# A change to a kernel

A Trainium2 kernel in raw Bass. Each change is traced through the code before it is run; then its result is given, and at the end why.

## The inputs

From the reference program:

~~~python
kernel_name = 'mk_lm_tower_d1_tok_ids4096_r4_dd9431'
~~~

The reference program's inputs, by name, type and shape:

~~~text
x: int32 [2, 2048]
L0_tok_W: float32 [1024, 4100]
L0_tok_b: float32 [1024]
L0_attn_w_qkv: float32 [1536, 1024]
L0_attn_b_qkv: float32 [1536]
L0_attn_w_o: float32 [1024, 1024]
L0_attn_b_o: float32 [1024]
L0_ffn_W_base: float32 [1024, 1024]
L0_ffn_b_base: float32 [1024]
L0_ffn_enc0: float32 [32, 1024]
L0_ffn_enc1: float32 [8, 1024]
L0_ffn_coefs0: float32 [3, 1024, 32]
L0_ffn_coefs1: float32 [3, 1024, 8]
L0_ffn_mask0: bool [3, 1024, 32]
L0_ffn_mask1: bool [3, 1024, 8]
~~~

## The kernel

This version passes the check below. Parts that the changes do not touch are left out, as marked.

~~~python
from contextlib import ExitStack
import numpy as np
import concourse.bass as bass
from concourse import mybir
P = 128
F32 = mybir.dt.float32
F32R = mybir.dt.float32r
BF16 = mybir.dt.bfloat16
I32 = mybir.dt.int32
U8 = mybir.dt.uint8
ALU = mybir.AluOpType
ACT = mybir.ActivationFunctionType
AX = mybir.AxisListType.X
BATCH, SEQ, D, VOCAB, ORDER = 2, 2048, 1024, 1024, 4
HEADS, KV_HEADS, HD = 32, 8, 32
GROUP = HEADS // KV_HEADS
Q_DIM, KV_DIM = HEADS * HD, KV_HEADS * HD
QKV_DIM = Q_DIM + 2 * KV_DIM
EPS = 1e-5
R0, R1, E = 32, 8, 3
R = R0 + R1
SBUF_BYTES = 212832
SCALING = 16.0 / 32.0
DC = D // P
TOKENS = BATCH * SEQ
CT = 512
CHUNKS = TOKENS // CT
TPC = CT // P
QK_TILES = (Q_DIM + KV_DIM) // P
Q_TILES = Q_DIM // P
TILES = TOKENS // P
W_SLOTS = 4
FOUR_EARLY = 2
WR_AT = (SBUF_BYTES - 4 * DC * R - 4 * 7 * P - 4 * 24 * D) // 4
NORM_BEHIND = 3
QT = SEQ // P
QC = SEQ // CT
ALL_HEADS = BATCH * HEADS
GROUPS = ALL_HEADS // GROUP
MASKED = -1e30
K_ROWS, M_ROW = 96, 96
class Steps:
    def __init__(self, eng, sem, base):
        self.eng, self.sem, self.at = eng, sem, base
    def do(self, ins):
        self.at = self.at + 1
        ins.then_inc(self.sem, 1)
        self.eng.wait_ge(self.sem, self.at)
def pass_waits(eng, passed):
    eng.sem_inc(passed, 1)
def stats_at(n):
    return (2, 4, 6, 8) if n == 0 else (0, 2, 4, 6)
def turns_at(n):
    return (6, 8) if n == 0 else (5, 7)
def load_queries(sp, hand, q_hi, q_lo, g, c):
    for r, q in enumerate((q_hi, q_hi, q_lo)):
        rows = q[g * P:(g + 1) * P, c * CT:(c + 1) * CT]
        sp.dma_start(hand.qs[c][r * HD:(r + 1) * HD].bitcast(F32), rows.rearrange("(h d) t -> d h t", d=HD)
                     ).then_inc(hand.q_loaded[c], 16)
def load_keys(sp, dst, strips, g, c, loaded):
    for r, k in enumerate(strips):
        sp.dma_start(dst[r * HD:(r + 1) * HD, c * CT:(c + 1) * CT].bitcast(F32),
                     k[g * HD:(g + 1) * HD, c * CT:(c + 1) * CT]).then_inc(loaded[c], 16)
class Handover:
    def __init__(self, nc, ctx):
        sb = lambda n, s, d: ctx.enter_context(nc.sbuf_tensor(n, s, d))
        sem = lambda n: ctx.enter_context(nc.semaphore(n))
        self.ident = sb("ident", [P, P], F32)
        with ExitStack() as of_b:
            held = lambda n, s, d: of_b.enter_context(nc.sbuf_tensor(n, s, d))
            self.consts_in, self.masks = held("consts_in", [P, 3, P], F32), held("masks", [P, 6, P], BF16)
        with ExitStack() as of_c:
            held = lambda n, s, d: of_c.enter_context(nc.sbuf_tensor(n, s, d))
# ... lines 74 to 77 left out
        with ExitStack() as of_a:
            held = lambda n, s, d: of_a.enter_context(nc.sbuf_tensor(n, s, d))
            self.hbuf = held("hbuf", [P, 2, TPC, D], F32)
        with ExitStack() as of_b:
            held = lambda n, s, d: of_b.enter_context(nc.sbuf_tensor(n, s, d))
            self.qs = [held(f"qs{c}", [P, GROUP, CT], F32R) for c in range(2)]
            self.k_max, self.k_score = held("k_max", [P, SEQ], F32R), held("k_score", [P, SEQ], F32R)
        with ExitStack() as of_prep:
            held = lambda n, s, d: of_prep.enter_context(nc.sbuf_tensor(n, s, d))
            held("below_prep", [P, 6 * D], F32)
            self.cf, self.mkf = held("cf", [P, DC, E, R], F32), held("mkf", [P, DC, E, R], F32)
        with ExitStack() as of_c:
            held = lambda n, s, d: of_c.enter_context(nc.sbuf_tensor(n, s, d))
# ... lines 91 to 94 left out
        with ExitStack() as early:
            held = lambda n, s, d: early.enter_context(nc.sbuf_tensor(n, s, d))
# ... lines 97 to 111 left out
def part_a(nc, hand, x_ctx, tables, tok_b, w_qkv_t, b_qk, b_v, rope, h_dram, q_hi, q_lo, k_hi, k_lo, v_dram, ident_in,
           mask_qk, mask_kq, coefs, mask, fourier_t):
    with ExitStack() as ctx:
        sb = lambda n, s, d: ctx.enter_context(nc.sbuf_tensor(n, s, d))
        sem = lambda n: ctx.enter_context(nc.semaphore(n))
# ... lines 117 to 141 left out
        tr_ps = ctx.enter_context(nc.psum_tensor("tr_ps", [P, 2, DC, P], F32))
        qk_ps = ctx.enter_context(nc.psum_tensor("qk_ps", [P, 2, CT], F32))
        v_ps = ctx.enter_context(nc.psum_tensor("v_ps", [P, 2, 512], F32))
# ... lines 145 to 162 left out
        LAST = CHUNKS - 1
# ... lines 164 to 175 left out
            def store_h(m, t):
                sp.wait_ge(h_ready, m * TPC + t + 1)
                sp.dma_start(h_dram[m * CT + t * P:m * CT + (t + 1) * P, :], hbuf[:, m % 2, t, :]
                             ).then_inc(h_stored[t], 16)
            def store_rotated(n, f):
                sp.wait_ge(rlo_done, n * QK_TILES + f + 1)
                b, cols = n // QC, slice((n % QC) * CT, (n % QC + 1) * CT)
                hi, lo, row = (q_hi, q_lo, b * Q_DIM + f * P) if f < Q_TILES else \
                    (k_hi, k_lo, b * KV_DIM + (f - Q_TILES) * P)
                for dst, src in ((hi, rot_hi), (lo, rot_lo)):
                    sp.dma_start(dst[row:row + P, cols], src[:, f % 2, :].bitcast(F32)).then_inc(rot_stored[f % 2], 16)
            def store_v(n, t):
                sp.wait_ge(v_done, n * TPC + t + 1)
                sp.dma_start(v_dram[n // QC, :, (n % QC) * TPC + t, :], vt[:, t, :]).then_inc(v_stored[t], 16)
# ... lines 190 to 226 left out
            def gather(m, t, k):
                if k == 0 and m == 1:
                    pool.wait_ge(w_lo_done, DC)
                if k == 0 and m >= 2:
                    pool.wait_ge(tr_ready, (m - 2) * TPC + t + 1)
                if m + k > 0:
                    pool.wait_ge(gathered[t], 16 * (m * ORDER + k))
                pass_waits(pool, pool_passed)
                j = t * ORDER + k
                nc.gpsimd.indirect_dma_start(
                    hbuf[:, m % 2, t, :], None, tables[k], bass.IndirectOffsetOnAxis(ap=idx[:, m, j:j + 1], axis=0),
                    compute_op=ALU.bypass if k == 0 else ALU.add).then_inc(gathered[t], 16)
# ... lines 239 to 256 left out
        def _(act):
# ... lines 258 to 261 left out
            def deviation(m, t):
                act.wait_ge(var_ready, m * TPC + t + 1)
                nc.scalar.activation(std[:], var[:], ACT.Sqrt).then_inc(std_ready, 1)
            def normalise(m, t):
                act.wait_ge(norm_ready, m * TPC + t + 1)
                act.wait_ge(h_stored[t], 16 * (m + 1))
                h = hbuf[:, m % 2, t, :]
                nc.scalar.activation(h, h, ACT.Identity, scale=rstd[:, t:t + 1], bias=shift[:, t:t + 1]
                                     ).then_inc(xn_ready, 1)
            def x_high(m, t):
                if m > 0 and t < 2:
                    act.wait_ge(qk_ready, m * QK_TILES)
                if m > 0 and t >= 2:
                    act.wait_ge(v_ready, (m - 1) * TPC + t + 1)
                act.wait_ge(tr_ready, m * TPC + t + 1)
                nc.scalar.copy(x_hi[:, :, t * P:(t + 1) * P], tr_ps[:, t % 2]).then_inc(x_hi_done, 1)
            def add_bias(n, f):
                at = n * QK_TILES + f
                act.wait_ge(qk_ready, at + 1)
                if at >= 2:
                    act.wait_ge(rot_done, at - 1)
                nc.scalar.activation(qf[:, f % 2, :], qk_ps[:, f % 2, :], ACT.Identity,
                                     bias=bqk[:, f:f + 1]).then_inc(qf_done, 1)
            def rot_high(n, f):
                at = n * QK_TILES + f
                act.wait_ge(rot_done, at + 1)
                if at >= 2:
                    act.wait_ge(rot_stored[f % 2], 32 * (at // 2))
                nc.scalar.copy(rot_hi[:, f % 2, :], qrot[:, f % 2, :]).then_inc(rhi_done, 1)
            for t in range(0, TPC, 2):
# ... lines 292 to 317 left out
        def _(dve):
# ... lines 319 to 323 left out
            LN_STEPS, ROT_STEPS = 4, 3
            def layer_norm(m, t):
# ... lines 326 to 328 left out
                dve.wait_ge(gathered[t], 16 * ORDER * (m + 1))
                nc.vector.tensor_tensor(h, h, tokb[:], ALU.add).then_inc(h_ready, 1)
                dve.wait_ge(h_ready, at + 1)
                step.do(nc.vector.bn_stats(stats[:, 0, :], h[:, 0:512]))
                step.do(nc.vector.bn_stats(stats[:, 1, :], h[:, 512:1024]))
                pass_waits(dve, dve_passed)
                step.do(nc.vector.bn_aggr(mv[:], stats[:].rearrange("p a s -> p (a s)")))
                nc.vector.tensor_scalar(var[:], mv[:, 1:2], EPS, None, ALU.add).then_inc(var_ready, 1)
                dve.wait_ge(std_ready, at + 1)
                if at >= TPC:
# ... lines 339 to 343 left out
            def x_low(m, t):
                dve.wait_ge(x_hi_done, m * TPC + t + 1)
                sl = slice(t * P, (t + 1) * P)
                nc.vector.tensor_tensor(x_lo[:, :, sl], tr_ps[:, t % 2], x_hi[:, :, sl].bitcast(F32),
                                        ALU.subtract).then_inc(x_lo_done, 1)
            swap = [i ^ 1 for i in range(32)]
            def rotate(n, f):
                at = n * QK_TILES + f
                step = Steps(dve, rot_step, at * ROT_STEPS)
                s = f % 2
                dve.wait_ge(qf_done, at + 1)
                if f == 0:
                    dve.wait_ge(tab_loaded, 16 * (n + 1))
                pass_waits(dve, dve_passed)
                step.do(nc.vector.stream_shuffle(qsw[:, s, :], qf[:, s, :], swap))
                step.do(nc.vector.tensor_tensor(qsw[:, s, :], qsw[:, s, :], tab[:, 1, :], ALU.mult))
                step.do(nc.vector.tensor_tensor(qrot[:, s, :], qf[:, s, :], tab[:, 0, :], ALU.mult))
                nc.vector.tensor_tensor(qrot[:, s, :], qrot[:, s, :], qsw[:, s, :], ALU.add).then_inc(rot_done, 1)
            def rot_low(n, f):
                dve.wait_ge(rhi_done, n * QK_TILES + f + 1)
                nc.vector.tensor_tensor(rot_lo[:, f % 2, :], qrot[:, f % 2, :], rot_hi[:, f % 2, :].bitcast(F32),
                                        ALU.subtract).then_inc(rlo_done, 1)
            def values(n, t):
                dve.wait_ge(v_ready, n * TPC + t + 1)
                if n > 0:
                    dve.wait_ge(v_stored[t], 16 * n)
                nc.vector.tensor_tensor(vt[:, t], v_ps[:, t % 2, 0:KV_DIM], bv[:], ALU.add).then_inc(v_done, 1)
            for t in range(0, TPC, 2):
                layer_norm(0, t)
# ... lines 373 to 395 left out
        def _(pe):
            pe.wait_ge(consts, 64)
            def transpose(m, t):
                at = m * TPC + t
                pe.wait_ge(xn_ready, at + 1)
                if at >= 2:
                    pe.wait_ge(x_lo_done, at - 1)
                for c in range(DC):
                    mm = nc.tensor.transpose(tr_ps[:, t % 2, c, :], hbuf[:, m % 2, t, c * P:(c + 1) * P],
                                             ident[:])
                mm.then_inc(tr_ready, 1)
            def queries_keys(n, f):
                at = n * QK_TILES + f
# ... lines 409 to 412 left out
                for c in range(DC):
                    w = (w_hi[:, c, f * P:(f + 1) * P], w_lo[:, c, f * P:(f + 1) * P])
                    x = (x_hi[:, c, :], x_lo[:, c, :])
                    for k, (a, b) in enumerate(((0, 0), (0, 1), (1, 0))):
                        mm = nc.tensor.matmul(qk_ps[:, f % 2, :], w[a], x[b], start=(c == 0 and k == 0),
                                              stop=(c == DC - 1 and k == 2))
                mm.then_inc(qk_ready, 1)
            def values(n, t):
                at = n * TPC + t
                pe.wait_ge(x_lo_done, at + 1)
                if at >= 2:
                    pe.wait_ge(v_done, at - 1)
                for c in range(DC):
                    w = (w_hi[:, c, Q_DIM + KV_DIM:], w_lo[:, c, Q_DIM + KV_DIM:])
                    x = (x_hi[:, c, t * P:(t + 1) * P], x_lo[:, c, t * P:(t + 1) * P])
                    for k, (a, b) in enumerate(((0, 0), (1, 0), (0, 1))):
                        mm = nc.tensor.matmul(v_ps[:, t % 2, 0:KV_DIM], x[b], w[a], start=(c == 0 and k == 0),
                                              stop=(c == DC - 1 and k == 2))
                mm.then_inc(v_ready, 1)
            transpose(0, 0)
            transpose(0, 1)
# ... lines 434 to 450 left out
def score_steps():
    return [(c, i) for c in range(QH) for i in [c] + list(range(c))]
def max_units():
    heads_of = lambda diagonal, t: GROUP // (t + 1) if diagonal and t < 2 else 1
    return [(c, kc, t, range(h, h + heads_of(kc == c, t))) for c in range(QC) for kc in range(c + 1)
            for t in range(TPC) for h in range(0, GROUP, heads_of(kc == c, t))]
def masked_late(unit):
    c, kc, t, heads = unit
    return kc == c and len(heads) == 1
QW = CT // 2
QH = SEQ // QW
STEPS, MAXES = score_steps(), max_units()
NS, NM = len(STEPS), len(MAXES)
FIRST_OF = [min(s for s, (c, _) in enumerate(STEPS) if c == k) for k in range(QH)]
LAST_OF = [max(s for s, (c, _) in enumerate(STEPS) if c == k) for k in range(QH)]
LAST_OF_ROWS = [LAST_OF[2 * k + 1] for k in range(QC)]
FIRST_OF_ROWS = [FIRST_OF[2 * k] for k in range(QC)]
K_LAST = [max(s for s, (_, i) in enumerate(STEPS) if i // 2 == k) for k in range(QC)]
K_FIRST = [min(s for s, (_, i) in enumerate(STEPS) if i // 2 == k) for k in range(QC)]
SLOTS, SUM_SLOTS = 8, 4
SCORE_SLOTS, MAX_BANKS = 2, 3
LAG = 3
def sum_sets():
    sets = []
    for c in range(QH):
        if c % 2 == 0:
            sets.append((FIRST_OF[c],))
        rest = range(FIRST_OF[c] + 1 - c % 2, LAST_OF[c] + 1)
        sets += [(k, k + 1) for k in rest[::2]]
    return sets
SETS = sum_sets()
SET_OF = [j for j, steps in enumerate(SETS) for s in steps]
DIRECT = [len(SETS) - k for k in (8, 6, 4, 2, 1)]
def unsummed(g, j):
    return g == GROUPS - 1 and j in DIRECT
def sums_made(g, j):
    return g * len(SETS) + sum(not unsummed(g, k) for k in range(j + 1))
LEAD, FIRST_LEAD = 18, 14
TURN_AFTER = 5
FOUR_AT, FOUR_EVERY, DELTA_AT, DELTA_EVERY = 8, 2, 50, 1
W_O_GROUP, DEN_GROUP, DEN_PARTS = 2, 11, 8
DEN_COLS = SEQ * HEADS // P // DEN_PARTS
W_IN, EARLY_W1 = 3, 3
def max_entries():
    ends = [max(n for n, u in enumerate(MAXES) if u[0] == c) for c in range(QC)]
    entries = []
    for n in range(NM):
        for c in range(QC - 1):
            if n == ends[c] + 1 + TURN_AFTER:
                entries.append((n * (NS - 1) // NM, "turn", c))
        entries.append((n * (NS - 1) // NM, "max", n))
    return entries + [(NS - 1, "turn", QC - 1)]
ENTRIES = max_entries()
NE = len(ENTRIES)
AT_STEP = [[n for n, e in enumerate(ENTRIES) if e[0] == k] for k in range(NS)]
TURN_OF = [[n for n, e in enumerate(ENTRIES) if e[1:] == ("turn", c)][0] for c in range(QC)]
K_MAX_LAST = [max(n for n, e in enumerate(ENTRIES) if e[1] == "max" and MAXES[e[2]][1] == k) for k in range(QC)]
LAST_MAX = [max(n for n, u in enumerate(MAXES) if u[0] == c) for c in range(QC)]
def entries_in(s, first, last):
    lead = lambda k: min(FIRST_LEAD + k + k // 3, k + LEAD) if first else k + LEAD
    return [(k // NS, n) for k in range(lead(s), lead(s + 1)) if k < NS or not last for n in AT_STEP[k % NS]]
def load_attended(sp, hand, o_dram, recip_dram, t):
    b, s, cols = t // QT, t % 2, slice((t % QT) * P, (t % QT + 1) * P)
    part = o_dram[b * Q_DIM:(b + 1) * Q_DIM, cols]
    sp.dma_start(hand.o_in[:, s, 0], part.rearrange("(c p) t -> p c t", p=P)).then_inc(hand.o_loaded[s], 16)
    by_head = recip_dram[b * HEADS:(b + 1) * HEADS, cols].rearrange("(c j) t -> j c t", j=P // HD)
    for j in range(P // HD):
        sp.dma_start(hand.o_in[j * HD:(j + 1) * HD, s, 1], by_head[j:j + 1].broadcast_to([HD, DC, P])
                     ).then_inc(hand.o_loaded[s], 16)
def part_b(nc, hand, w0_hi, w0_lo, q_hi, q_lo, k_hi, k_lo, v_dram, o_dram, den_dram, recip_dram, w_o_t, w_base_t,
           w1_dram, enc, fourier_t):
    with ExitStack() as ctx:
        sb = lambda n, s, d: ctx.enter_context(nc.sbuf_tensor(n, s, d))
        sem = lambda n: ctx.enter_context(nc.semaphore(n))
        hand.qs = hand.qs + [sb(f"qs{c}", [P, GROUP, CT], F32R) for c in range(2, QC)]
        qs, k_max, k_score, ident, masks = hand.qs, hand.k_max, hand.k_score, hand.ident, hand.masks
        vs = sb("vs", [P, QT, HD], F32)
        ones = sb("ones", [P, HD], F32)
        mpart = sb("mpart", [P, GROUP * TPC, QC], F32)
        mcol = sb("mcol", [P, GROUP * TPC], F32)
        m_hi = sb("m_hi", [GROUP * TPC, P], F32R)
        m_lo = sb("m_lo", [GROUP * TPC, P], F32R)
        w_raw = sb("w_raw", [P, D], F32)
        den = w_raw[:, 0:SEQ * HEADS // P]
        with ExitStack() as early:
            held = lambda n, rows, d: early.enter_context(nc.sbuf_tensor(n, [rows, D], d))
            enc_sb, tw = held("enc_sb", R, F32), held("tw", R, F32)
            enc_lo, tw_lo = held("enc_lo", R, F32R), held("tw_lo", R, F32R)
            enc3, tw3 = held("enc3", 3 * R, F32R), held("tw3", 3 * R, F32R)
        probs = sb("probs", [P, SLOTS, 2, GROUP, QW], F32)
        sums = sb("sums", [P, SUM_SLOTS, GROUP, QW], F32)
        od_sb = sb("od_sb", [P, 2, 2, QW], F32)
        ident_m, mqk = masks[:, 0, :], masks[:, 5, :]
        mkq = masks[:, 1:2, :].broadcast_to([P, 2, P])
        st_ps = ctx.enter_context(nc.psum_tensor("st_ps", [P, SCORE_SLOTS, GROUP, QW], F32))
        mx_ps = ctx.enter_context(nc.psum_tensor("mx_ps", [P, MAX_BANKS, CT], F32))
        od_ps = ctx.enter_context(nc.psum_tensor("od_ps", [P, 2, QW], F32))
        slot_ps = [st_ps[:, k].rearrange("p h q -> p (h q)") for k in range(SCORE_SLOTS)]
        q_loaded, k_max_loaded, stored, four_in = hand.q_loaded, hand.k_max_loaded, hand.stored, hand.four_in
        k_score_loaded = [sem(f"k_score_loaded{c}") for c in range(QC)]
        v_loaded = [sem(f"v_loaded{c}") for c in range(QC)]
        ones_done, k_ones_done = sem("ones_done"), sem("k_ones_done")
        enc_in, base_in = sem("enc_in"), [sem(f"base_in{c}") for c in range(DC)]
        enc_hi_done, enc_lo_done, enc_rows = sem("enc_hi_done"), sem("enc_lo_done"), sem("enc_rows")
        tw_ready, tw_done, tw_hi_done = sem("tw_ready"), sem("tw_done"), sem("tw_hi_done")
        tw_lo_done, tw_rows = sem("tw_lo_done"), sem("tw_rows")
        delta_ready, delta_taken = sem("delta_ready"), sem("delta_taken")
        w1_ready, w1_stored = sem("w1_ready"), sem("w1_stored")
        w_raw_in, w0_hi_done, w0_lo_done = sem("w_raw_in"), sem("w0_hi_done"), sem("w0_lo_done")
        den_loaded, den_inverted = sem("den_loaded"), sem("den_inverted")
        max_ready, max_done, max_all = sem("max_ready"), sem("max_done"), sem("max_all")
        m_hi_done, m_rows = sem("m_hi_done"), sem("m_rows")
        st_ready, exp_done = sem("st_ready"), sem("exp_done")
        sum_step, sum_done, batch_done = sem("sum_step"), sem("sum_done"), sem("batch_done")
        od_copied = sem("od_copied")
        LOAD, STORE = 3 * 16, 2 * 16
        block = ctx.enter_context(nc.Block())
        def groups(group):
            for g in range(GROUPS):
                group(g, g == 0, g == GROUPS - 1)
        @block.sync
        def _(sp):
            def load_q(g, c):
                load_queries(sp, hand, q_hi, q_lo, g, c)
            def load_k(dst, g, c, loaded):
                load_keys(sp, dst, (k_hi, k_lo, k_hi), g, c, loaded)
            def load_v(g, c):
                b, h = g // KV_HEADS, g % KV_HEADS
                sp.dma_start(vs[:, c * TPC:(c + 1) * TPC, :],
                             v_dram[b, :, c * TPC:(c + 1) * TPC, h * HD:(h + 1) * HD]).then_inc(v_loaded[c], 16)
            def store(g, c):
                sp.wait_ge(od_copied, g * QH + c + 1)
                sp.dma_start(o_dram[g * P:(g + 1) * P, c * QW:(c + 1) * QW], od_sb[:, c % 2, 0, :]
                             ).then_inc(stored[c % 2], 16)
                sp.dma_start(den_dram[g * GROUP:(g + 1) * GROUP, c * QW:(c + 1) * QW], od_sb[0:P:HD, c % 2, 1, :]
                             ).then_inc(stored[c % 2], 16)
            def send_rows(g, c):
                sp.wait_ge(m_hi_done, g * QC + c + 1)
                for r, m in enumerate((m_hi, m_lo)):
                    if r == 1:
                        sp.wait_ge(max_done, g * NE + TURN_OF[c] + 1)
                    sp.dma_start(qs[c][M_ROW + r:M_ROW + r + 1].bitcast(F32).rearrange("a h (t p) -> a (h t) p", p=P),
                                 m[:].bitcast(F32)).then_inc(m_rows, 16)
            def load_base(c):
                sp.dma_start(hand.base[:, c, :], w_base_t[c * P:(c + 1) * P, :]).then_inc(base_in[c], 16)
            def output_weight(g):
                c = g - W_O_GROUP
                if c == 0:
                    sp.wait_ge(w1_stored, 16 * DC)
                if 0 < c < DC:
                    sp.wait_ge(w0_lo_done, 2 * c)
                if 0 <= c < DC:
                    sp.dma_start(w_raw[:], w_o_t[c * P:(c + 1) * P, :]).then_inc(w_raw_in, 16)
            def first_reciprocals(g):
                parts = lambda a: a[0:HEADS].rearrange("h (a t) -> (h a) t", a=P // HEADS)
                if g == DEN_GROUP:
                    sp.wait_ge(w0_lo_done, 2 * DC)
                    for s in range(2):
                        sp.wait_ge(stored[s], STORE * (GROUPS // BATCH) * QH // 2)
                    sp.dma_start(den, parts(den_dram)).then_inc(den_loaded, 16)
                if g == DEN_GROUP + 2:
                    sp.wait_ge(den_inverted, DEN_PARTS)
                    sp.dma_start(parts(recip_dram), den).then_inc(hand.recip_stored, 16)
                if g == GROUPS - 1:
                    sp.wait_ge(hand.recip_stored, 16)
            def group(g, first, last):
                output_weight(g)
                first_reciprocals(g)
                def after_scores(s):
                    sp.wait_ge(st_ready, 2 * (g * NS + s + 1))
                def next_q(c):
                    if not last:
                        after_scores(LAST_OF_ROWS[c])
                        load_q(g + 1, c)
                    elif c < 2:
                        after_scores(LAST_OF_ROWS[c])
                        load_attended(sp, hand, o_dram, recip_dram, c)
                def next_k_max(c):
                    if not last:
                        sp.wait_ge(max_ready, g * NE + K_MAX_LAST[c] + 1)
                        load_k(k_max, g + 1, c, k_max_loaded)
                    elif c % 2 == 1:
                        sp.wait_ge(max_ready, g * NE + max(K_MAX_LAST[c - 1:c + 1]) + 1)
                        sp.dma_start(hand.w_in[c // 2][:], w1_dram[c // 2 * P:(c // 2 + 1) * P, :]
                                     ).then_inc(hand.w1_loaded[c // 2], 16)
                def next_k_score(c):
                    if not last:
                        after_scores(K_LAST[c])
                        load_k(k_score, g + 1, c, k_score_loaded)
                def next_v(c):
                    if not last:
                        sp.wait_ge(batch_done, g * NS + K_LAST[c] + 1)
                        load_v(g + 1, c)
                next_q(0)
                if not first:
                    store(g - 1, QH - 1)
                store(g, 0)
                send_rows(g, 2)
                next_k_max(0)
                store(g, 1)
                store(g, 2)
                next_q(1)
                next_k_max(1)
                store(g, 3)
                next_k_max(2)
                next_k_max(3)
                send_rows(g, 3)
                store(g, 4)
                next_q(2)
                if not last:
                    send_rows(g + 1, 0)
                store(g, 5)
                if not last:
                    send_rows(g + 1, 1)
                next_k_score(0)
                store(g, 6)
                next_k_score(1)
                next_v(0)
                next_k_score(2)
                next_v(1)
                next_q(3)
                next_k_score(3)
                next_v(2)
                next_v(3)
            def rows_sent(dst, row, src, sent):
                sp.dma_start(dst[row:row + R].bitcast(F32), src[0:R].bitcast(F32)).then_inc(sent, 16)
# ... lines 677 to 707 left out
        def _(pool):
# ... lines 709 to 726 left out
            step = Steps(pool, sum_step, 0)
            def probs_of(g, s, k, lo):
                return probs[:, (g * NS + s) % SLOTS, k, :, lo:QW]
            def exp_waited(g, s, k):
                pool.wait_ge(exp_done, 2 * (g * NS + s) + k + 1)
            def set_sum(g, j):
                q = sums_made(g, j) - 1
# ... lines 734 to 738 left out
                if len(wide) == 1:
                    exp_waited(g, diagonal[0], 1)
                    nc.gpsimd.tensor_tensor(at[:, :, P:QW], probs_of(g, diagonal[0], 0, P),
                                            probs_of(g, diagonal[0], 1, P), ALU.add).then_inc(sum_done, 1)
                    return
                exp_waited(g, *wide[1])
# ... lines 745 to 747 left out
                if diagonal:
                    lo, last = P, (diagonal[0], 1)
                else:
                    lo, last = 0, wide[3]
                exp_waited(g, *last)
                nc.gpsimd.tensor_tensor(at[:, :, lo:QW], at[:, :, lo:QW], probs_of(g, *last, lo), ALU.add
                                        ).then_inc(sum_done, 1)
            summed = [(g, j) for g in range(GROUPS) for j in range(len(SETS)) if not unsummed(g, j)]
            last_use = [g * NS + SETS[j][-1] for g, j in summed]
            for g in range(GROUPS):
                for j in range(len(SETS)):
                    if not unsummed(g, j):
                        set_sum(g, j)
        @block.scalar
        def _(act):
            def exps(g, s, half):
                c, i = STEPS[s]
                n, lo = g * NS + s, P if i == c and half == 1 else 0
                act.wait_ge(st_ready, 2 * n + half + 1)
                if half == 0 and n >= SLOTS:
                    g_old, s_old = divmod(n - SLOTS, NS)
                    act.wait_ge(batch_done, n - SLOTS + 1)
                    if not unsummed(g_old, SET_OF[s_old]):
                        act.wait_ge(sum_done, sums_made(g_old, SET_OF[s_old]))
                nc.scalar.activation(probs[:, n % SLOTS, half, :, lo:QW], st_ps[:, half, :, lo:QW], ACT.Exp,
                                     scale=float(HD) ** -0.5).then_inc(exp_done, 1)
            def take(g, c):
                act.wait_ge(batch_done, g * NS + LAST_OF[c] + 1)
                if g * QH + c >= 2:
                    act.wait_ge(stored[c % 2], STORE * (g * (QH // 2) + c // 2))
                nc.scalar.copy(od_sb[:, c % 2], od_ps[:]).then_inc(od_copied, 1)
            def weight_high(c, n):
                cols = slice(n * 512, (n + 1) * 512)
                act.wait_ge(w_raw_in, 16 * (c + 1))
                nc.scalar.copy(w0_hi[:, c, cols], w_raw[:, cols]).then_inc(w0_hi_done, 1)
            def group(g, first, last):
                for s in range(NS):
                    k = s - LAG - 1
                    if k % NS in LAST_OF and not (first and k < 0):
                        take(g if k >= 0 else g - 1, LAST_OF.index(k % NS))
                    for half in range(2):
                        exps(g, s, half)
                    if 0 <= g - W_O_GROUP < DC and s in (8, 10):
                        weight_high(g - W_O_GROUP, (8, 10).index(s))
            act.wait_ge(enc_in, 16)
            nc.scalar.copy(enc3[0:R], enc_sb[:]).then_inc(enc_hi_done, 1)
            act.wait_ge(tw_ready, DC)
            nc.scalar.activation(tw3[0:R], slot_ps[0][0:R, :], ACT.Identity, scale=SCALING).then_inc(tw_hi_done, 1)
            nc.scalar.activation(tw[:], slot_ps[0][0:R, :], ACT.Identity, scale=SCALING).then_inc(tw_done, 1)
            for c in range(DC):
                act.wait_ge(delta_ready, c + 1)
                nc.scalar.copy(hand.four[c][:], slot_ps[(c + 1) % 2]).then_inc(delta_taken, 1)
            groups(group)
            take(GROUPS - 1, QH - 1)
        @block.vector
        def _(dve):
            nc.vector.memset(ones[:], 1.0).then_inc(ones_done, 1)
            dve.wait_ge(hand.masks_done, 3)
            def row_max(g, n, unit):
                c, kc, t, heads = MAXES[unit]
                e, w = g * NE + n, CT if kc < c else (t + 1) * P
                rows = slice(heads[0] * TPC + t, heads[-1] * TPC + t + 1, TPC)
                scored = mx_ps[:, e % MAX_BANKS, 0:len(heads) * w].rearrange("p (h w) -> p h w", w=w)
                dve.wait_ge(max_ready, e + 1)
                if unit - 1 in LAST_MAX or (unit == 0 and g > 0):
                    dve.wait_ge(max_all, g * QC + c)
                if masked_late(MAXES[unit]):
                    over = masks[:, 5 - t:6].rearrange("p b w -> p (b w)")
                    nc.vector.tensor_tensor_reduce(scored[:, 0], scored[:, 0], over, 1.0, MASKED, ALU.add, ALU.max, mpart[:, rows, kc]).then_inc(max_done, 1)
                else:
                    nc.vector.tensor_reduce(mpart[:, rows, kc], scored, AX, ALU.max).then_inc(max_done, 1)
                if unit in LAST_MAX:
                    dve.wait_ge(max_done, e + 1)
                    nc.vector.tensor_reduce(mcol[:], mpart[:, :, 0:c + 1], AX, ALU.max).then_inc(max_all, 1)
            def maxima_rows(g, n, c):
                e = g * NE + n
                mt_ps = mx_ps[0:GROUP * TPC, e % MAX_BANKS, 0:P]
                dve.wait_ge(max_ready, e + 1)
                if g * QC + c > 0:
                    dve.wait_ge(m_rows, 32 * (g * QC + c))
                nc.vector.tensor_scalar(m_hi[:], mt_ps, -1.0, None, ALU.mult).then_inc(m_hi_done, 1)
                dve.wait_ge(m_hi_done, g * QC + c + 1)
                nc.vector.scalar_tensor_tensor(m_lo[:], mt_ps, -1.0, m_hi[:].bitcast(F32),
                                               ALU.mult, ALU.subtract).then_inc(max_done, 1)
            def take(g, n):
                _, what, which = ENTRIES[n]
                if what == "max":
                    row_max(g, n, which)
                else:
                    maxima_rows(g, n, which)
            def weight_low(c, n):
                cols = slice(n * 512, (n + 1) * 512)
                dve.wait_ge(w0_hi_done, 2 * c + n + 1)
                nc.vector.tensor_tensor(w0_lo[:, c, cols], w_raw[:, cols], w0_hi[:, c, cols].bitcast(F32), ALU.subtract
                                        ).then_inc(w0_lo_done, 1)
            def group(g, first, last):
                for s in range(NS):
                    for more, n in entries_in(s, first, last):
                        take(g + more, n)
                    if 0 <= g - W_O_GROUP < DC and s in (12, 14):
                        weight_low(g - W_O_GROUP, (12, 14).index(s))
                    if g == DEN_GROUP + 1 and s % 4 == 3 and s // 4 < DEN_PARTS:
                        part = den[:, s // 4 * DEN_COLS:(s // 4 + 1) * DEN_COLS]
                        dve.wait_ge(den_loaded, 16)
                        nc.vector.reciprocal(part, part).then_inc(den_inverted, 1)
            for k in range(FIRST_LEAD):
                for n in AT_STEP[k]:
                    take(0, n)
            groups(group)
        @block.tensor
        def _(pe):
            pe.wait_ge(hand.masks_done, 3)
            def row_scores(g, e, unit):
                c, kc, t, heads = MAXES[unit]
                if t == 0 and heads[0] == 0 and kc == 0:
                    pe.wait_ge(q_loaded[c], LOAD * (g + 1))
# ... lines 864 to 871 left out
                if diagonal and not late:
                    over = mqk.rearrange("p (h w) -> p h w", h=1).broadcast_to([P, many, P])
                    mm = nc.tensor.matmul(out[:, :, w - P:w], ident_m, over, start=False, stop=True)
                mm.then_inc(max_ready, 1)
            def turn(g, e, c):
                pe.wait_ge(max_all, g * QC + c + 1)
                nc.tensor.transpose(mx_ps[0:GROUP * TPC, e % MAX_BANKS, 0:P], mcol[:], ident[:]).then_inc(max_ready, 1)
            def give(g, n):
                _, what, which = ENTRIES[n]
                e = g * NE + n
                if e >= MAX_BANKS:
                    pe.wait_ge(max_done, e - (MAX_BANKS - 1))
                if what == "max":
                    row_scores(g, e, which)
                else:
                    turn(g, e, which)
            def scores(g, s, half):
                c, i = STEPS[s]
                n, kt, diagonal = g * NS + s, 2 * i + half, i == c
                lo = P if diagonal and half == 1 else 0
                if s in FIRST_OF_ROWS and half == 0:
                    pe.wait_ge(m_rows, 32 * (g * QC + FIRST_OF_ROWS.index(s) + 1))
                if s in K_FIRST and half == 0:
                    pe.wait_ge(k_score_loaded[i // 2], LOAD * (g + 1))
                if n > 0:
                    pe.wait_ge(exp_done, 2 * n + half - 1)
                elif half == 0:
                    pe.wait_ge(delta_taken, DC)
                    pe.wait_ge(k_ones_done, 1)
                    pe.wait_ge(ones_done, 1)
                at = c % 2 * QW
                for h in range(0, GROUP, 2):
                    out = st_ps[:, half, h:h + 2, :]
                    mm = nc.tensor.matmul(out[:, :, lo:QW], k_score[0:M_ROW + 2, kt * P:(kt + 1) * P],
                                          qs[c // 2][0:M_ROW + 2, h:h + 2, at + lo:at + QW], start=True,
                                          stop=not diagonal)
                    if diagonal:
                        mm = nc.tensor.matmul(out[:, :, lo:lo + P], ident_m, mkq, start=False, stop=True)
                mm.then_inc(st_ready, 1)
            def values(g, s):
                c, i = STEPS[s]
                n = g * NS + s
                if s in K_FIRST:
                    pe.wait_ge(v_loaded[i // 2], 16 * (g + 1))
                if s in FIRST_OF and g * QH + c > 0:
                    pe.wait_ge(od_copied, g * QH + c)
                for k in range(2):
                    lo = P if i == c and k == 1 else 0
                    for h in range(GROUP):
                        mm = nc.tensor.matmul(od_ps[h * HD:(h + 1) * HD, 0, lo:QW], vs[:, 2 * i + k, :],
                                              probs[:, n % SLOTS, k, h, lo:QW], start=s in FIRST_OF and k == 0,
                                              stop=False)
                return mm
            def denominators(g, s):
                c, i = STEPS[s]
                n, j = g * NS + s, SET_OF[s]
# ... lines 928 to 938 left out
            def straight(g, s):
                c, i = STEPS[s]
                n = g * NS + s
                for k in range(2):
                    lo = P if i == c and k == 1 else 0
                    for h in range(GROUP):
                        mm = nc.tensor.matmul(od_ps[h * HD:(h + 1) * HD, 1, lo:QW], ones[:],
                                              probs[:, n % SLOTS, k, h, lo:QW], start=False, stop=s in LAST_OF and k == 1)
                return mm
            def products(g, s):
                mm = values(g, s)
                if unsummed(g, SET_OF[s]):
                    mm = straight(g, s)
                elif s == SETS[SET_OF[s]][-1]:
                    mm = denominators(g, s)
                mm.then_inc(batch_done, 1)
            def batch(g, s):
                if s >= 0:
                    products(g, s)
                elif g > 0:
                    products(g - 1, s + NS)
            def group(g, first, last):
                for s in range(NS):
                    entries = entries_in(s, first, last)
                    ends = min(2, len(entries) // 2)
                    for more, n in entries[:ends]:
                        give(g + more, n)
                    scores(g, s, 0)
                    for more, n in entries[ends:len(entries) - ends]:
                        give(g + more, n)
                    scores(g, s, 1)
                    for more, n in entries[len(entries) - ends:]:
                        give(g + more, n)
                    batch(g, s - LAG)
            def fourier(c):
                if c == 0:
                    pe.wait_ge(hand.prep, 4)
                pe.wait_ge(four_in[c], 16)
                for n in range(2):
                    mm = nc.tensor.matmul(slot_ps[0][0:R, n * 512:(n + 1) * 512], hand.wr[:, c, :],
                                          hand.four[c][:, n * 512:(n + 1) * 512], start=(c == 0), stop=(c == DC - 1))
                mm.then_inc(tw_ready, 1)
            def delta(c):
                if c == 0:
                    pe.wait_ge(enc_rows, 32)
                    pe.wait_ge(tw_rows, 32)
                if c >= 2:
                    pe.wait_ge(delta_taken, c - 1)
                for n in range(2):
                    mm = nc.tensor.matmul(slot_ps[(c + 1) % 2][:, n * 512:(n + 1) * 512], enc3[:, c * P:(c + 1) * P],
                                          tw3[:, n * 512:(n + 1) * 512], start=True, stop=True)
                mm.then_inc(delta_ready, 1)
            upfront = [n for k in range(FIRST_LEAD) for n in AT_STEP[k]]
            for j, n in enumerate(upfront):
# ... lines 993 to 998 left out
            for s in range(NS - LAG, NS):
                pe.wait_ge(exp_done, 2 * ((GROUPS - 1) * NS + s + 1))
                batch(GROUPS - 1, s)
def part_c(nc, hand, w0_hi, w0_lo, o_dram, den_dram, recip_dram, h_dram, w1_dram, b_o, b_base, out):
    with ExitStack() as ctx:
        sb = lambda n, s, d: ctx.enter_context(nc.sbuf_tensor(n, s, d))
        sem = lambda n: ctx.enter_context(nc.semaphore(n))
# ... lines 1006 to 1016 left out
        t2_ps = ctx.enter_context(nc.psum_tensor("t2_ps", [P, DC, P], F32))
        o_ps = ctx.enter_context(nc.psum_tensor("oc_ps", [P, D], F32))
        f_ps = ctx.enter_context(nc.psum_tensor("f_ps", [P, D], F32))
        second_ps = ctx.enter_context(nc.psum_tensor("second_ps", [P, D], F32))
# ... lines 1021 to 1023 left out
        B_STORES = 2 * 16 * GROUPS * QH // 2
# ... lines 1025 to 1034 left out
        O_LOAD = 16 * (1 + P // HD)
        block = ctx.enter_context(nc.Block())
        @block.sync
        def _(sp):
            def load_o(t):
                if t == QT:
                    sp.wait_ge(recip_stored, 32)
                load_attended(sp, hand, o_dram, recip_dram, t)
            def load_h(t):
                sp.dma_start(h_in[:, t % 2, :], h_dram[t * P:(t + 1) * P, :]).then_inc(h_loaded[t % 2], 16)
            def load_w1(c):
                if c >= W_IN:
                    sp.wait_ge(w_lo_done, c - W_IN + 1)
                sp.dma_start(w_in[c % W_IN][:], w1_dram[c * P:(c + 1) * P, :]).then_inc(w1_loaded[c % W_IN], 16)
            load_h(0)
            sp.dma_start(bo[:], b_o.rearrange("(a d) -> a d", a=1).broadcast_to([P, D])).then_inc(bo_in, 16)
            load_w1(2)
            load_h(1)
            sp.dma_start(bb[:], b_base.rearrange("(a d) -> a d", a=1).broadcast_to([P, D])).then_inc(bb_in, 16)
            for c in range(W_IN, 6):
                load_w1(c)
# ... lines 1056 to 1078 left out
        def _(pool):
            pool.wait_ge(bo_in, 16)
            for t in range(TILES):
                pool.wait_ge(h_loaded[t % 2], 16 * (t // 2 + 1))
                nc.gpsimd.tensor_tensor(h_in[:, t % 2, :], h_in[:, t % 2, :], bo[:], ALU.add).then_inc(hb_done, 1)
                if t == 0:
                    pool.wait_ge(bb_in, 16)
                pool.wait_ge(xn_ready, t + 1)
                nc.gpsimd.tensor_tensor(h1[:, t % 2, :], h1[:, t % 2, :], bb[:], ALU.add).then_inc(h1b_done, 1)
        @block.scalar
        def _(act):
            def a_high(t):
                act.wait_ge(a_ready, t + 1)
                if t >= 1:
                    act.wait_ge(o_ready, t)
                nc.scalar.copy(a_hi[:], a_f[:]).then_inc(a_hi_done, 1)
            def x_high(t):
                act.wait_ge(t2_ready, t + 1)
                if t >= 1:
                    act.wait_ge(f_ready, t)
                nc.scalar.copy(x_hi[:], t2_ps[:]).then_inc(x_hi_done, 1)
            def weight_high(c):
                act.wait_ge(w1_loaded[c % W_IN], 16 * (c // W_IN + 1))
                nc.scalar.copy(w1_hi[:, c, :], w_in[c % W_IN][:]).then_inc(w_hi_done, 1)
            a_high(0)
# ... lines 1104 to 1106 left out
            for t in range(TILES):
                act.wait_ge(var_ready, t + 1)
                nc.scalar.activation(std[:], var[:], ACT.Sqrt).then_inc(std_ready, 1)
                if t == 0:
# ... lines 1111 to 1116 left out
        def _(dve):
            LN_STEPS = 4
            def weight_low(c):
                dve.wait_ge(w_hi_done, c + 1)
                nc.vector.tensor_tensor(w1_lo[:, c, :], w_in[c % W_IN][:], w1_hi[:, c, :].bitcast(F32), ALU.subtract
                                        ).then_inc(w_lo_done, 1)
            def attended(t):
                dve.wait_ge(o_loaded[t % 2], O_LOAD * (t // 2 + 1))
                if t >= 1:
                    dve.wait_ge(a_lo_done, t)
                nc.vector.tensor_tensor(a_f[:], o_in[:, t % 2, 0], o_in[:, t % 2, 1], ALU.mult).then_inc(a_ready, 1)
            def a_low(t):
                dve.wait_ge(a_hi_done, t + 1)
                nc.vector.tensor_tensor(a_lo[:], a_f[:], a_hi[:].bitcast(F32), ALU.subtract).then_inc(a_lo_done, 1)
            def normalised(t):
# ... lines 1132 to 1136 left out
                else:
                    dve.wait_ge(stored[s], B_STORES)
                nc.vector.tensor_tensor(h1[:, s, :], out_ps(t)[:], h_in[:, s, :], ALU.add).then_inc(h1_done, 1)
                dve.wait_ge(h1_done, t + 1)
                st = Steps(dve, ln_step, t * LN_STEPS)
# ... lines 1142 to 1144 left out
                st.do(nc.vector.bn_aggr(mv[:], stats[:].rearrange("p a s -> p (a s)")))
                nc.vector.tensor_scalar(var[:], mv[:, 1:2], EPS, None, ALU.add).then_inc(var_ready, 1)
                dve.wait_ge(std_ready, t + 1)
                st.do(nc.vector.reciprocal(rstd[:], std[:]))
# ... lines 1149 to 1152 left out
            def finished(t):
                dve.wait_ge(f_ready, t + 1)
                dve.wait_ge(h1b_done, t + 1)
                nc.vector.tensor_tensor(h1[:, t % 2, :], f_ps[:], h1[:, t % 2, :], ALU.add).then_inc(out_done, 1)
            def x_low(t):
                dve.wait_ge(x_hi_done, t + 1)
                nc.vector.tensor_tensor(x_lo[:], t2_ps[:], x_hi[:].bitcast(F32), ALU.subtract).then_inc(x_lo_done, 1)
# ... lines 1160 to 1182 left out
            def product(into, x, l):
                for c in range(DC):
                    for k, (a, b) in enumerate(((0, 0), (0, 1), (1, 0))):
                        for n in range(2):
                            mm = nc.tensor.matmul(into[:, n * 512:(n + 1) * 512], x[a][:, c, :],
                                                  (w_hi, w_lo)[b][l][:, c, n * 512:(n + 1) * 512],
                                                  start=(c == 0 and k == 0), stop=(c == DC - 1 and k == 2))
                return mm
            def attention_out(t):
                pe.wait_ge(a_lo_done, t + 1)
                if t >= 2:
                    pe.wait_ge(h1_done, t)
                product(out_ps(t), (a_hi, a_lo), 0).then_inc(o_ready, 1)
            def turn_x(t):
                pe.wait_ge(xn_ready, t + 1)
                if t >= 1:
                    pe.wait_ge(x_lo_done, t)
                for c in range(DC):
                    mm = nc.tensor.transpose(t2_ps[:, c, :], xn[:, c * P:(c + 1) * P], ident[:])
                mm.then_inc(t2_ready, 1)
            def last_layer(t):
                pe.wait_ge(x_lo_done, t + 1)
                if t >= 1:
                    pe.wait_ge(out_done, t)
                product(f_ps, (x_hi, x_lo), 1).then_inc(f_ready, 1)
# ... lines 1208 to 1218 left out
def build(nc, x_ctx, t0, t1, t2, t3, tok_b, w_qkv_t, b_qk, b_v, w_o_t, b_o, w_base_t, b_base, enc, coefs, mask,
          rope, fourier_t, ident, mask_qk, mask_kq, out):
    scratch = lambda n, s, d: nc.dram_tensor(n, s, d, kind="Internal").ap()
# ... lines 1222 to 1231 left out
    with ExitStack() as ctx:
# ... lines 1233 to 1235 left out
        w0_hi, w0_lo = (ctx.enter_context(nc.sbuf_tensor(n, [P, DC, D], F32R)) for n in ("w0_hi", "w0_lo"))
# ... lines 1237 to 1239 left out
def rope_table():
    inv = (1.0 / np.float32(10000.0) ** (np.arange(0, HD, 2, dtype=np.float32) / np.float32(HD))).astype(np.float32)
    ang = np.arange(SEQ, dtype=np.float32)[:, None] * inv[None, :]
    cos, sin = np.cos(ang).T, np.sin(ang).T
    cos = np.repeat(cos, 2, axis=0)
    sin = np.stack([-sin, sin], axis=1).reshape(HD, SEQ)
    tab = np.tile(np.stack([cos, sin], axis=1), (P // HD, 1, 1))
    tab = tab.reshape(P, 2, QC, CT).transpose(2, 0, 1, 3)
    return np.ascontiguousarray(np.concatenate([tab] * BATCH)).astype(np.float32)
def fourier_matrix_t():
    n = D
    o = np.arange(n)
    rows = np.zeros((n, n))
    rows[0] = 1.0 / np.sqrt(n)
    f = np.arange(1, (n - 1) // 2 + 1)
    ang = 2.0 * np.pi * ((f[:, None] * o[None, :]) % n) / n
    rows[1:2 * len(f):2] = np.sqrt(2.0 / n) * np.cos(ang)
    rows[2:2 * len(f) + 1:2] = np.sqrt(2.0 / n) * np.sin(ang)
    rows[n - 1] = np.where(o % 2 == 0, 1.0, -1.0) / np.sqrt(n)
    return rows.astype(np.float32)
def kernel(**inputs):
# ... lines 1261 to 1291 left out
    for name, value in arrays.items():
        value = np.ascontiguousarray(value)
        maps[f"in_{name}"] = value
        args.append(nc.dram_tensor(f"in_{name}", value.shape, mybir.dt.from_np(value.dtype), kind="ExternalInput").ap())
    args.append(nc.dram_tensor("out_dram", (TOKENS, D), F32, kind="ExternalOutput").ap())
# ... lines 1297 to 1300 left out
~~~

## The check

Each version is built for the chip and then run in the instruction-level simulator with its race detector on. The run must end, and the outputs must be finite and agree with the reference within bounds. A version can fail by a data race, a semaphore race, a deadlock, NaN or inf, wrong values, a read of memory that it has not written, or a refusal by the build. The simulator fills memory that was never written with NaN and refuses most reads of bytes that still belong to an earlier tile.

## Change 1, to the kernel above

~~~diff
--- before.py
+++ after.py
@@ -541,7 +541,7 @@
         sums = sb("sums", [P, SUM_SLOTS, GROUP, QW], F32)
         od_sb = sb("od_sb", [P, 2, 2, QW], F32)
         ident_m, mqk = masks[:, 0, :], masks[:, 5, :]
-        mkq = masks[:, 1:2, :].broadcast_to([P, 2, P])
+        mkq = masks[:, 1:2, :].broadcast_to([P, GROUP, P])
         st_ps = ctx.enter_context(nc.psum_tensor("st_ps", [P, SCORE_SLOTS, GROUP, QW], F32))
         mx_ps = ctx.enter_context(nc.psum_tensor("mx_ps", [P, MAX_BANKS, CT], F32))
         od_ps = ctx.enter_context(nc.psum_tensor("od_ps", [P, 2, QW], F32))
@@ -560,7 +560,7 @@
         den_loaded, den_inverted = sem("den_loaded"), sem("den_inverted")
         max_ready, max_done, max_all = sem("max_ready"), sem("max_done"), sem("max_all")
         m_hi_done, m_rows = sem("m_hi_done"), sem("m_rows")
-        st_ready, exp_done = sem("st_ready"), sem("exp_done")
+        st_ready, st_masked, exp_done = sem("st_ready"), sem("st_masked"), sem("exp_done")
         sum_step, sum_done, batch_done = sem("sum_step"), sem("sum_done"), sem("batch_done")
         od_copied = sem("od_copied")
         LOAD, STORE = 3 * 16, 2 * 16
@@ -763,7 +763,10 @@
             def exps(g, s, half):
                 c, i = STEPS[s]
                 n, lo = g * NS + s, P if i == c and half == 1 else 0
-                act.wait_ge(st_ready, 2 * n + half + 1)
+                if i == c:
+                    act.wait_ge(st_masked, 2 * (g * QH + c) + half + 1)
+                else:
+                    act.wait_ge(st_ready, 2 * n + half + 1)
                 if half == 0 and n >= SLOTS:
                     g_old, s_old = divmod(n - SLOTS, NS)
                     act.wait_ge(batch_done, n - SLOTS + 1)
@@ -835,6 +838,11 @@
                     row_max(g, n, which)
                 else:
                     maxima_rows(g, n, which)
+            def mask_scores(g, s, half):
+                lo = half * P
+                at = st_ps[:, half, :, lo:lo + P]
+                dve.wait_ge(st_ready, 2 * (g * NS + s) + half + 1)
+                nc.vector.tensor_tensor(at, at, mkq, ALU.add).then_inc(st_masked, 1)
             def weight_low(c, n):
                 cols = slice(n * 512, (n + 1) * 512)
                 dve.wait_ge(w0_hi_done, 2 * c + n + 1)
@@ -842,7 +850,14 @@
                                         ).then_inc(w0_lo_done, 1)
             def group(g, first, last):
                 for s in range(NS):
-                    for more, n in entries_in(s, first, last):
+                    entries = entries_in(s, first, last)
+                    ends, diagonal = min(2, len(entries) // 2), STEPS[s][0] == STEPS[s][1]
+                    for half, part in enumerate((entries[:ends], entries[ends:len(entries) - ends])):
+                        for more, n in part:
+                            take(g + more, n)
+                        if diagonal:
+                            mask_scores(g, s, half)
+                    for more, n in entries[len(entries) - ends:]:
                         take(g + more, n)
                     if 0 <= g - W_O_GROUP < DC and s in (12, 14):
                         weight_low(g - W_O_GROUP, (12, 14).index(s))
@@ -904,9 +919,7 @@
                     out = st_ps[:, half, h:h + 2, :]
                     mm = nc.tensor.matmul(out[:, :, lo:QW], k_score[0:M_ROW + 2, kt * P:(kt + 1) * P],
                                           qs[c // 2][0:M_ROW + 2, h:h + 2, at + lo:at + QW], start=True,
-                                          stop=not diagonal)
-                    if diagonal:
-                        mm = nc.tensor.matmul(out[:, :, lo:lo + P], ident_m, mkq, start=False, stop=True)
+                                          stop=True)
                 mm.then_inc(st_ready, 1)
             def values(g, s):
                 c, i = STEPS[s]
~~~

### Trace

1. Hunks in diff order.
   - `mkq`: the broadcast of `masks[:, 1:2, :]` grows from `[P, 2, P]` to `[P, GROUP, P]`, that is [128, 4, 128], BF16 in SBUF.
   - A new semaphore `st_masked`.
   - `exps`: on diagonal steps (`i == c`) the wait moves from `st_ready` to `st_masked`.
   - New `mask_scores` on Vector: an in-place add on `st_ps[:, half, :, lo:lo + P]`.
   - Vector `group`: the entries are cut in three, with the masks between the parts.
   - Tensor `scores`: the mask matmul is gone and `stop=True` always.

2. Is the added value the same? The old matmul gave `ident_m.T @ mkq` on `out[:, :, lo:lo + P]`, with lo 0 for half 0 and 128 for half 1. The new code has `lo = half * P`, the same columns for four heads at once. Is `ident_m` a plain identity? The code that fills `masks` is left out, but `row_scores` adds `mqk` through `ident_m`, while `row_max` adds `masks[:, 5 - t:6]` directly on late units. Those two agree only if it is one. Partition k and column q pair as before, so the values match.

3. Operand legality. `at` is fp32 in PSUM, and `mkq` is bf16 in SBUF with a step of 0 over heads. Only one tensor input is in PSUM, which the Trainium skill's PSUM page requires, and the output is a 4-byte dtype. A slot is 4*256*4 = 4096 bytes, two banks: heads 0-1 in one, heads 2-3 in the next. Does a Vector write over two banks hold? The skill's SBUF page measured Vector PSUM writes stepping a 2 KiB row into the next bank of the same partition. `row_max` already mixes PSUM fp32 with bf16 masks in one Vector instruction. Input and output are the same pattern, so there is no shifted overlap.

4. Who writes `masks` before Vector reads it? The Vector block opens with `dve.wait_ge(hand.masks_done, 3)`, the same wait the tensor block uses. No part of the mask matmul carried a wait, so its removal drops none.

5. Semaphore counts. `score_steps` puts the diagonal first for each c. The diagonal steps are 0, 1, 3, 6, 10, 15, 21 and 28, with NS = 36. That makes two increments per c and 16 per group.
   - g=0, c=0, half 0 waits for 1 and half 1 for 2.
   - g=0, c=4 (step 10) waits for 9 and 10.
   - g=15, c=7 waits for 2*(120+7)+1 = 255 and 256, and the total is 16*16 = 256.
   
   Vector is the only incrementer, in queue order. `mask_scores` waits `st_ready` at 2n+half+1, exactly the value of the last matmul of that half.

6. Ordering on `st_ps`. Tensor writes a half and increments `st_ready`. Vector waits, adds and increments `st_masked`. Scalar waits and reads. For half 0 the exponent also reads columns 128-255, which only Tensor wrote; that is ordered through Vector's wait. The next write of the half waits `exp_done` at 2n+half-1, which is the exponent of step n-1 and the same half, itself after the mask. The order therefore closes around the loop.

7. Bank conflicts. Half 0 has banks 0-1 of `st_ps` and half 1 has banks 2-3; `mx_ps` has three more and `od_ps` one, eight in all. While Vector masks half 0, Tensor may write half 1 or an `mx_ps` bank and Scalar may read the earlier half 1. All are other banks. Each matmul of two heads covers at most 512 columns in one bank with `start=True, stop=True`. Nothing accumulates onto the engine-written data, so written bits do not matter.

8. Does the interleaving match Tensor's? Tensor gives `entries[:ends]`, scores half 0, gives the middle, scores half 1, then gives the rest, with `ends = min(2, len(entries) // 2)`. Vector uses the same cut. An empty list has ends = 0 and three empty parts. One entry falls in the middle, once. All entries are still taken in order.

9. Can Vector and Tensor block each other? There are 140 maxima (6*16 + 4*11) plus 4 turns, so NE = 144, near four per step. `give` waits `max_done` at e-2, for entries that precede it in Vector's order too. `scores(s, 0)` waits the exponent of step n-1, whose masks precede it in Vector's order. `mask_scores(s, 0)` waits only for a score that Tensor issues after entries Vector has already taken. This pair has no cycle.

10. The loop through the sync queue. Turns fall at list steps 4, 10, 21 and 35. With lead 18 in a middle group: turn(g,2) at s=3, turn(g,3) at s=17, turn(g+1,0) at s=22, turn(g+1,1) at s=28.
    - `maxima_rows(g,2)` at s=3 waits for rows (g,1). They were sent in group g-1 after `store(g-1,5)`, copied at Scalar step 20+4 = 24.
    - `maxima_rows(g,3)` at s=17 waits for rows (g,2), sent after `store(g,0)`, copied at step 4.
    - `maxima_rows(g+1,0)` at s=22 waits for rows (g,3), sent after `next_k_max(3)`, whose entry 139's unit is given at s=16, and the turn of s=17.
    - `maxima_rows(g+1,1)` at s=28 waits for rows (g+1,0), behind `store(g,4)` (step 18) and scores of step 20.
    
    Could a withheld mask stop one of these? The masks each needs are at steps no later than 20, or 24 of the prior group, already passed in Vector's order.

11. Tensor's row waits: step 10 needs rows (g,2), from s=3 and the copy of step 4; step 21 needs rows (g,3), from s=17. Steps 0 and 3 need rows sent in the prior group. Each precedes its mask on every queue.

12. First group: turns 0 and 1 fall in the upfront 14 steps, and turn 2 at s=5, since the range there is 20 to 21. `maxima_rows(0,2)` needs 64 on `m_rows`, sent in left-out sync lines that the diff leaves alone. Step 10 still finds rows (0,2) sent after `store(0,0)`. In the last group `next_k_max` waits for entries of its own group, all given by s=17.

13. Other Vector waits. `weight_low` at s=12 and 14 waits for Scalar's copies after exponents of steps 8 and 10. Those need masks up to step 10, already issued. The `den_loaded` wait at group 12 needs a DMA issued at group 11's start, behind stores of the first eight groups. `sum_done` depends only on Pool and earlier exponents. No cycle appears here either.

14. Weighing. One semaphore is added and no SBUF or PSUM allocation. `row_scores`, `set_sum` and `denominators` are partly left out, but the diff touches none of them. The riskiest new access is Vector's in-place write on `st_ps` between Tensor's write and Scalar's read. `dve.wait_ge(st_ready, 2 * (g * NS + s) + half + 1)` closes the first side and `act.wait_ge(st_masked, 2 * (g * QH + c) + half + 1)` the second. The coupling of Vector to the scores could have brought a deadlock, but the matching order of steps 8 to 11 excludes it. The forecast is a pass.

Verdict before the run: it passes the check (chance of passing: 90 in 100).

### Result

The version passed the check. It also gave the right result on a Trainium2 chip.

## Why change 1 passed

A near version deadlocked:

~~~text
DeadlockException: Deadlock detected!
simulate(): machine quiescent with 46 timeline(s) still parked — deadlock:
  core 0 I-10807: parked on SemWait { wait: SyncWait { sync_type: semaphore, id: 212, ant_name: Some("st_masked"), wait_mode: sem_ge_imm, wait_value: Some(3), wait_reg: None }, receive_overhead_ns: 8 }
  core 0 I-14809: parked on SemWait { wait: SyncWait { sync_type: semaphore, id: 206, ant_name: Some("max_ready"), wait_mode: sem_ge_imm, wait_value: Some(69), wait_reg: None }, receive_overhead_ns: 7 }
[cut]
~~~

From that version to this one:

~~~diff
--- before.py
+++ after.py
@@ -853,7 +853,10 @@
                     entries = entries_in(s, first, last)
                     ends, diagonal = min(2, len(entries) // 2), STEPS[s][0] == STEPS[s][1]
-                    for j, (more, n) in enumerate(entries):
-                        if diagonal and j in (ends, len(entries) - ends):
-                            mask_scores(g, s, 0 if j == ends else 1)
+                    for half, part in enumerate((entries[:ends], entries[ends:len(entries) - ends])):
+                        for more, n in part:
+                            take(g + more, n)
+                        if diagonal:
+                            mask_scores(g, s, half)
+                    for more, n in entries[len(entries) - ends:]:
                         take(g + more, n)
                     if 0 <= g - W_O_GROUP < DC and s in (12, 14):
~~~

The fragile place is the number of masks Vector issues per diagonal step. Scalar waits for two increments of `st_masked` per diagonal, `2 * (g * QH + c) + half + 1`. In this version `if diagonal: mask_scores(g, s, half)` stands after the inner loop over `part`, so both halves are masked even when a part is empty.

The near version tied the masks to entry indices, `j in (ends, len(entries) - ends)`. Step 0 of the first group has four entries, so both indices are 2 and only half 0 is masked; step 1 likewise. `st_masked` stops at 2. Step 1's mask even lets the exponent of step 0, half 1 through unmasked. Scalar then waits for 3, as I-10807 shows.

Tensor at step 2 gives two of eight entries, indices 66 and 67, then `scores(0, 2, 0)` waits for `exp_done` 3 while it stands at 2. Vector waits for entry 68, which is `max_ready` 69, the value on I-14809. Both messages match the recount.

The rule comes from the code: each counted wait needs every increment that its value counts, on every trip. The order Tensor write, Vector add, Scalar read is kept by the `st_ready` and `st_masked` waits.

The trace in hindsight. The forecast was right. Steps 5 and 8 decided it: two increments per diagonal, and the same cut as Tensor's, with empty parts allowed. Step 8 tried lists of none and one but not four entries, the case that broke the near version; the printed code masks both halves there too.

Step 10 is false in "entry 139's unit": unit 139 is entry 142, after three turns; s=16 holds. Step 13 says too much in "`sum_done` depends only on Pool and earlier exponents": part of `set_sum` is left out, and the printed `last_use` list of batch steps points to a further wait on Tensor before a slot of `sums` is reused.

Step 2 inferred the identity in `masks` from the two uses of the mask, since its filling is left out; step 12 relied on unseen sync lines. The pass settles both for this run. The separate correct result on the chip covers the in-place PSUM write of step 3.

To carry over. When work is inserted into a loop at computed split points and another engine counts it, run the list lengths where the points coincide or fall past the end, and check that each trip still makes every increment waited for.
